# A change to a kernel

A Trainium2 kernel in raw Bass. Each change is traced through the code before it is run; then its result is given, and at the end why.

## The inputs

From the reference program:

~~~python
kernel_name = 'mk_recurrent_d1_jaxref_r8_1667d9'
~~~

The reference program's inputs, by name, type and shape:

~~~text
L0_attn_hidden_states: float32 [2, 1024, 256]
L0_attn_in_proj_w: float32 [1344, 256]
L0_attn_conv_w: float32 [768, 4]
L0_attn_conv_b: float32 [768]
L0_attn_dt_bias: float32 [64]
L0_attn_A_log: float32 [64]
L0_attn_D: float32 [64]
L0_attn_norm_w: float32 [512]
L0_attn_out_proj_w: float32 [256, 512]
L0_ffn_router_w: float32 [256, 8]
L0_ffn_gate_w: float32 [8, 256, 512]
L0_ffn_up_w: float32 [8, 256, 512]
L0_ffn_down_w: float32 [8, 512, 256]
~~~

## The kernel

This version passes the check below. Parts that the changes do not touch are left out, as marked.

~~~python
from contextlib import ExitStack
import concourse.bass as bass
import numpy as np
from concourse import mybir
FP32 = mybir.dt.float32
I32 = mybir.dt.int32
U32 = mybir.dt.uint32
ALU = mybir.AluOpType
ACT = mybir.ActivationFunctionType
AX = mybir.AxisListType
P = 128
BATCH, SEQ, DM = 2, 1024, 256
DIN, HEADS, HD, NST, KC = 512, 64, 8, 128, 4
EXPERTS, DFF = 8, 512
EPS = 1e-5
TOK = BATCH * SEQ
TILES = TOK // P
TB = SEQ // P
GT = 4
GROUPS = TILES // GT
GW = GT * P
QB = TB // GT
DK = DM // P
HB = DIN // P
XB = HB + 2
LEVELS = 7
SUF, NEXT = LEVELS - 1, LEVELS
SLOTS = NEXT + 1
XSLOTS = SUF + 1
KF = DFF // P
NT = TILES + EXPERTS - 1
WE = DK * DFF * 2 + KF * DM
RW = HEADS + EXPERTS
XW = DM + 2
FXN = 4
RING_A, RING_D = 3, 5
C_ID, C_SUM, C_ONE, C_TRI, C_SHIFT = 0, 1, SLOTS + 1, SLOTS + 2, SLOTS + 3
C_MASK = C_SHIFT + 1
C_REACH = C_MASK + LEVELS - 1
N_CONST = C_REACH + 4
V_BIAS, V_ALOG, V_D = 0, HEADS, 2 * HEADS
# ... lines 42 to 56 left out
def log1p_coefficients():
    cheb = np.polynomial.chebyshev.Chebyshev.interpolate(
        lambda u: np.log1p(u) / u, LOG1P_DEGREE, domain=[0, 1])
    power = cheb.convert(kind=np.polynomial.Polynomial, domain=[-1, 1], window=[-1, 1])
    return [float(c) for c in power(np.polynomial.Polynomial([0.5, 1.0])).coef]
BLOCKS = HB + XB
CUT = [0, 2, 5, 8]
CHUNKS = {"rank": (1, 0), "conv": (0, 1), "flush": (0, 0), "pair": (3, 0), "head": (1, 1), "norm": (0, 0),
          "mid": (0, 5), "turn": (2, 0), "tail": (1, 0)}
ORDER = [*range(HB, BLOCKS), *range(HB)]
def steps_of(first, last):
    cut = CUT + [BLOCKS]
# ... lines 69 to 85 left out
def schedule():
    first = [("conv", 0, i) for i in ORDER]
    steps = first[:3] + [("rank", 0, 0)] + first[3:] + [("flush", 0, ORDER[-1]), ("pair", 0, 0), ("head", 0, 0),
                                                        ("turn", 0, 0)]
    for b in range(BATCH):
        steps += steps_of(b * TB, b == BATCH - 1)
    out, place, a, d = [], {}, 3 * GROUPS, 0
    for kind, t, i in steps:
        place[kind, t, i] = (a, d)
        out.append((kind, t, i, a, d))
        a, d = a + CHUNKS[kind][0], d + CHUNKS[kind][1]
    return out, place, a, d
def mixer_moe_kernel(nc, x_in, w_main, w_dr, conv_c, head_v, norm_c, w_out, w_gate, w_up, w_down,
                     consts, out):
    STEPS, AT, A_END, D_END = schedule()
    FIRST = STEPS.index(("pair", 0, 0, *AT["pair", 0, 0]))
    A_P1 = 3 * GROUPS
    COEF = log1p_coefficients()
    x_dram = x_in.rearrange("(t p) d -> p t d", p=P)
    out_dram = out.rearrange("(t p) d -> p t d", p=P)
    xs_dram = nc.dram_tensor("x_by_expert", [NT * P, XW], FP32).ap()
    g_dram = nc.dram_tensor("gate_rows", [TOK + 1, DM], FP32).ap()
    o_dram = nc.dram_tensor("mixer_rows", [TOK, DM], FP32).ap()
    xs_tiles = xs_dram.rearrange("(t p) d -> p t d", p=P)
    g_tiles = g_dram[0:TOK, :].rearrange("(t p) d -> p t d", p=P)
    o_tiles = o_dram.rearrange("(t p) d -> p t d", p=P)
    with ExitStack() as ctx:
        def sb(name, cols, dt=FP32):
            return ctx.enter_context(nc.sbuf_tensor(name, [P, cols], dt))
        def sem(name):
            return ctx.enter_context(nc.semaphore(name))
        CONST = sb("CONST", N_CONST * P)[:, :].rearrange("p (m t) -> p m t", m=N_CONST)
        W_MAIN = sb("W_MAIN", DK * 2 * (DIN + P))[:, :].rearrange("p (k n) -> p k n", k=DK)
        W_DR = sb("W_DR", DK * RW)[:, :].rearrange("p (k n) -> p k n", k=DK)
        CONVC = sb("CONVC", XB * 5)[:, :].rearrange("p (b j) -> p b j", j=5)
        HEADV = sb("HEADV", 3 * HEADS)
        DPART = sb("DPART", 1)
        NORMC = sb("NORMC", HB)
        W_OUT = sb("W_OUT", HB * DM)[:, :].rearrange("p (b n) -> p b n", b=HB)
        DT = sb("DT", TILES * HEADS)
        DA = sb("DA", TILES * HEADS)
        PROB = sb("PROB", TILES)
        POS = sb("POS", TILES, U32)
        EXPERT_OF = sb("EXPERT_OF", NT + 1, I32)
        VARS = sb("VARS", TILES)
        RNORM = sb("RNORM", TILES)
        MHALF = sb("MHALF", TILES)
        EA = sb("EA", HEADS)
        ZERO = sb("ZERO", XW)[:, :]
        ARENA_COLS = 41740
        ARENA = sb("ARENA", ARENA_COLS)
        EARLY = 4
        WEXP_FLAT = ARENA[:, FXN * XW:FXN * XW + EXPERTS * WE]
        WEXP = WEXP_FLAT.rearrange("p (e c) -> p e c", e=EXPERTS)
        place = [0]
        def part(cols):
            at = place[0]
            place[0] += cols
            assert place[0] <= ARENA_COLS, place[0]
            return ARENA[:, at:at + cols]
        XNT = part(DK * TOK).rearrange("p (k t) -> p k t", k=DK)
        HIST = part(XB * (KC - 1)).rearrange("p (b j) -> p b j", b=XB)
        CARRY = part(XB * (KC - 1)).rearrange("p (b j) -> p b j", b=XB)
        CTERM = part(XB * (KC - 1)).rearrange("p (b j) -> p b j", b=XB)
        XBC, GATE = [], []
        for _ in range(2):
# ... lines 152 to 156 left out
        XS = [part(XSLOTS * DIN).rearrange("p (l c) -> p l c", l=XSLOTS) for _ in range(2)]
        E = part(SLOTS * P).rearrange("p (l c h) -> p l c h", l=SLOTS, c=2)
        ETOT = [part(P).rearrange("p (c h) -> p c h", c=2) for _ in range(2)]
        E2 = [part(XSLOTS * HEADS).rearrange("p (l h) -> p l h", l=XSLOTS) for _ in range(2)]
        GM = [part((LEVELS - 1) * P).rearrange("p (l t) -> p l t", l=LEVELS - 1) for _ in range(2)]
        GD = [part(2) for _ in range(2)]
        GJUNK = part(2 * P)
        W0 = [part(P) for _ in range(2)]
        W1 = [part(P) for _ in range(2)]
        ET = [part(DIN) for _ in range(2)]
        ETN = [part(P) for _ in range(2)]
        ETS = [part(P) for _ in range(2)]
        SPW, SPP = part(2 * HEADS), part(2 * HEADS)
        DAR = [part(4 * HEADS).rearrange("p (c r h) -> p c r h", c=2, r=2) for _ in range(2)]
        Y = [part(DIN).rearrange("p (b t) -> p b t", b=HB) for _ in range(2)]
        PR = part(DIN // 2)
        HG = [part(DIN).rearrange("p (b t) -> p b t", b=HB) for _ in range(2)]
        SQ = [part(DIN).rearrange("p (b t) -> p b t", b=HB) for _ in range(2)]
        S = part(DIN)
        S1 = part(DIN)
        BT = [part(P) for _ in range(2)]
        XT = [part(DIN) for _ in range(2)]
        O = [part(DM) for _ in range(2)]
        place[0] = conv_end
        X = part(TILES * XW).rearrange("p (t d) -> p t d", d=XW)
        XN = X
        XNS = [part(GT * DM).rearrange("p (c d) -> p c d", c=GT) for _ in range(2)]
        XTS = [part(GT * DM).rearrange("p (c k t) -> p c k t", c=GT, k=DK) for _ in range(2)]
        STATS = part(TILES * 6).rearrange("p (t s) -> p t s", t=TILES)
        MV = part(TILES * 2).rearrange("p (t s) -> p t s", t=TILES)
        VE = part(TILES)
        RS = part(TILES)
        DTR = part(TILES * RW)
        TE = TILES * EXPERTS
        SIG, R1, R2, HOT, RANK, TOTS = (part(TE) for _ in range(6))
        CUM = [part(TE), part(TE)]
        IOTA, IOTAF = part(EXPERTS), part(EXPERTS)
        IOTAT, IOTATF = part(NT * EXPERTS), part(NT * EXPERTS)
        FIRST_OF = part(TILES)
        CNTI, CNTS = part(EXPERTS).bitcast(I32), part(EXPERTS).bitcast(I32)
        CNTF, BASE128 = part(EXPERTS), part(EXPERTS)
        ENDS = [part(EXPERTS), part(EXPERTS)]
        LE = part(NT * EXPERTS)
        EXF = part(NT)
        POSF = part(TILES)
        IOTAK = part(TILES)
        place[0] = 0
        FX = [part(XW) for _ in range(FXN)]
        place[0] = FXN * XW + EXPERTS * WE
        FXT = [part(DM).rearrange("p (k t) -> p k t", k=DK) for _ in range(2)]
        FT = [part(DFF) for _ in range(2)]
        FG = [part(DFF) for _ in range(2)]
        FH = [part(DFF) for _ in range(2)]
        FHT = [part(DFF).rearrange("p (k t) -> p k t", k=KF) for _ in range(2)]
        TZ = [part(DM) for _ in range(2)]
        FY = [part(DM) for _ in range(2)]
        TOKENS = part(NT).bitcast(U32)
        IDX_SEEN = part(1)
        IDX = [part(1).bitcast(U32) for _ in range(2)]
        ZX = part(TILES * DM)
        ZO = part(TILES * DM)
        place[0] = 0
        ZF = part(TILES * DM)
        BANKS = [ctx.enter_context(nc.psum_tensor(f"BANK{i}", [P, 512], FP32)) for i in range(RING_A + RING_D)]
        BA, BD = BANKS[:RING_A], BANKS[RING_A:]
        def sems(names):
            return [sem(n) for n in names.split()]
        a_written, a_moved, d_written, d_moved = sems("a_written a_moved d_written d_moved")
        dve_chain, sp_chain = sems("dve_chain sp_chain")
        x_loaded = [sem(f"x_loaded{g}") for g in range(GROUPS)]
        ident_in, consts_in, w_loaded, iota_made, zero_made, slots_zeroed = sems(
            "ident_in consts_in w_loaded iota_made zero_made slots_zeroed")
# ... lines 229 to 238 left out
        o_stored = sems("o_stored0 o_stored1")
# ... lines 240 to 242 left out
        fy_stored = sem("fy_stored")
        fxt_full, fxt_ready, fg_full, fu_full, ft_ready, fa_ready, fh_ready, fht_full, fht_ready, fy_full = sems(
            "fxt_full fxt_ready fg_full fu_full ft_ready fa_ready fh_ready fht_full fht_ready fy_full")
        tz_ready, fy_ready, token_kept, idx_made = sems("tz_ready fy_ready token_kept idx_made")
        zx_loaded, zo_loaded, rn_var, rn_ready, zo_scaled, z_stored = sems(
            "zx_loaded zo_loaded rn_var rn_ready zo_scaled z_stored")
        zf_loaded = [sem(f"zf_loaded{g}") for g in range(GROUPS)]
        z_made, z_out = ([sem(f"{n}{g}") for g in range(GROUPS)] for n in ("z_made", "z_out"))
        block = ctx.enter_context(nc.Block())
        def ident():
            return CONST[:, C_ID, :]
        def odd(ap, lev):
            m = 1 << lev
            if len(ap.shape) == 2:
                return ap.rearrange("p (q o m) -> p q o m", o=2, m=m)[:, :, 1, :]
            return ap.rearrange("p b (q o m) -> p b q o m", o=2, m=m)[:, :, :, 1, :]
        BX, BG, BU, BH = ([BANKS[i], BANKS[4 + i]] for i in range(4))
        Z_CHUNKS = (LEVELS - 1) // 2
        OFF, NEW = Z_CHUNKS, Z_CHUNKS + 1
        def bank_of_a(n):
            return BA[n % RING_A]
        def bank_of_d(n):
            return BD[n % RING_D]
        def a_of(kind, t, j=0):
            return AT[kind, t, 0][0] + j + 1
        def d_of(kind, t, j=0):
            return AT[kind, t, 0][1] + j + 1
        def conv_of(q, i):
            return AT["conv", q, i][1] + 1
        def before(q, i):
            n = ORDER.index(i)
            return None if n == 0 or (q > 0 and n in CUT) else ORDER[n - 1]
        def nth_acc(q, i):
            return q * XB + i - HB + 1
        def nth_tanh(q, i):
            return q * BLOCKS + ORDER.index(i) + 1
        def cols_of(t):
            return slice((t % GT) * P, (t % GT + 1) * P)
        def heads_of(ap, t, n=1):
            return ap[:, t * HEADS:(t + n) * HEADS]
        def load_expert(e):
            signal = expert_loaded[e]
            nc.sync.dma_start(WEXP[:, e, 0:DK * DFF].rearrange("p (k n) -> p k n", k=DK),
                            w_gate[e].rearrange("(k p) n -> p k n", p=P)).then_inc(signal, 16)
            nc.sync.dma_start(WEXP[:, e, DK * DFF:2 * DK * DFF].rearrange("p (k n) -> p k n", k=DK),
                            w_up[e].rearrange("(k p) n -> p k n", p=P)).then_inc(signal, 16)
            nc.sync.dma_start(WEXP[:, e, 2 * DK * DFF:].rearrange("p (k n) -> p k n", k=KF),
                            w_down[e].rearrange("(k p) n -> p k n", p=P)).then_inc(signal, 16)
        @block.sync
        def _(sp):
            consts_dram = consts.rearrange("p (m t) -> p m t", m=N_CONST)
            for g in range(GROUPS):
                if g == 1:
                    sp.dma_start(CONST[:, 0:C_SUM, :], consts_dram[:, 0:C_SUM, :]).then_inc(ident_in, 16)
                    sp.dma_start(W_DR, w_dr.rearrange("(k p) n -> p k n", p=P)).then_inc(ident_in, 16)
                sp.dma_start(X[:, g * GT:(g + 1) * GT, 0:DM],
                             x_dram[:, g * GT:(g + 1) * GT, :]).then_inc(x_loaded[g], 16)
            sp.dma_start(CONST[:, C_SUM:, :], consts_dram[:, C_SUM:, :]).then_inc(consts_in, 16)
            sp.dma_start(HEADV[:, :], head_v[0:1, :].to_broadcast([P, 3 * HEADS])).then_inc(consts_in, 16)
            for r in range(2):
                sp.dma_start(DPART[r * HEADS:(r + 1) * HEADS, :],
                             head_v[:, V_D:V_D + HEADS].rearrange("o h -> h o")).then_inc(consts_in, 16)
            sp.dma_start(CONVC, conv_c.rearrange("p (b j) -> p b j", j=KC + 1)).then_inc(consts_in, 16)
            sp.dma_start(NORMC[:, :], norm_c).then_inc(consts_in, 16)
            sp.dma_start(W_OUT, w_out.rearrange("(b p) n -> p b n", p=P)).then_inc(consts_in, 16)
            sp.dma_start(W_MAIN, w_main.rearrange("(k p) n -> p k n", p=P)).then_inc(w_loaded, 16)
            sp.wait_ge(zero_made, 1)
            sp.dma_start(xs_tiles, ZERO.unsqueeze(1).to_broadcast([P, NT, XW])).then_inc(slots_zeroed, 16)
            for t in range(TILES):
                sp.wait_ge(a_moved, a_of("tail", t))
                sp.dma_start(o_tiles[:, t:t + 1, :], O[t % 2].unsqueeze(1)).then_inc(o_stored[t % 2], 16)
                if t == TB + GT:
                    sp.wait_ge(hg_ready, TB + GT)
                    sp.wait_ge(scattered, 16 * TILES)
                    for k in range(FXN):
                        sp.dma_start(FX[k].unsqueeze(1), xs_tiles[:, k:k + 1, :]).then_inc(fx_loaded[k], 16)
                    for e in range(EARLY):
                        load_expert(e)
            for par in range(2):
                sp.wait_ge(o_stored[par], 16 * (TILES // 2))
            for e in range(EARLY, EXPERTS):
                load_expert(e)
            def load_x(k, slot):
                sp.wait_ge(fh_ready, k - (FXN - 1))
                sp.dma_start(FX[slot].unsqueeze(1), xs_tiles[:, bass.ds(k, 1), :]).then_inc(fx_loaded[slot], 16)
            with sp.Fori(1, NT // FXN) as i:
                for slot in range(FXN):
                    load_x(i * FXN + slot, slot)
            for k in range(NT // FXN * FXN, NT):
                load_x(k, k % FXN)
            sp.wait_ge(fy_stored, 16 * NT)
            for g in range(GROUPS):
                sp.dma_start(ZF[:, g * GT * DM:(g + 1) * GT * DM].rearrange("p (t d) -> p t d", d=DM),
                             g_tiles[:, g * GT:(g + 1) * GT, :]).then_inc(zf_loaded[g], 16)
            for g in range(GROUPS):
                sp.wait_ge(z_out[g], 1)
                sp.dma_start(out_dram[:, g * GT:(g + 1) * GT, :],
                             ZX[:, g * GT * DM:(g + 1) * GT * DM].rearrange("p (t d) -> p t d", d=DM)).then_inc(z_stored, 16)
            sp.wait_ge(z_stored, 16 * GROUPS)
        @block.gpsimd
        def _(pool):
            nc.gpsimd.memset(ZERO[:, 0:DM], 0.0)
            nc.gpsimd.memset(ZERO[:, DM:DM + 1], float(TOK))
            nc.gpsimd.memset(ZERO[:, DM + 1:XW], 0.0).then_inc(zero_made, 1)
# ... lines 347 to 353 left out
            for g in range(GROUPS):
                pool.wait_ge(var_ready, g + 1)
                nc.gpsimd.tensor_tensor(out=RS[:, g * GT:(g + 1) * GT], in0=VE[:, g * GT:(g + 1) * GT],
                                        in1=MHALF[:, 0:GT], op=ALU.pow).then_inc(rstd_ready, 1)
            pool.wait_ge(routed, 1)
            pool.wait_ge(slots_zeroed, 16)
            pool.wait_ge(xn_kept, GROUPS)
            for t in range(TILES):
                pool.indirect_dma_start(
                    out=xs_dram, out_offset=bass.IndirectOffsetOnAxis(ap=POS[:, t:t + 1], axis=0),
                    in_=XN[:, t, :], in_offset=None).then_inc(scattered, 16)
            pool.wait_ge(scattered, 16 * TILES)
            pool.wait_ge(da_ready, 1)
            def sources(t):
                par = t % 2
                if t > 1:
                    pool.wait_ge(x_scaled, (t - 1) * XSLOTS)
                pool.wait_ge(a_moved, a_of("pair", t - par, 1))
                nc.gpsimd.tensor_tensor(
                    out=E2[par], in0=E[:, 0:XSLOTS, par, :],
                    in1=heads_of(DT, t).unsqueeze(1).to_broadcast([P, XSLOTS, HEADS]), op=ALU.mult).then_inc(e2_ready, 1)
                pool.wait_ge(e2_ready, t + 1)
                pool.wait_ge(a_moved, a_of("head", t))
                for slot in range(XSLOTS):
                    if t > 1:
                        chunk = slot // 2 if slot < SUF else NEW
                        pool.wait_ge(d_moved, d_of("mid", t - 2, chunk))
                    nc.gpsimd.tensor_tensor(
                        out=XS[par][:, slot, :].rearrange("p (a h) -> p a h", a=HD),
                        in0=E2[par][:, slot, :].unsqueeze(1).to_broadcast([P, HD, HEADS]),
                        in1=XT[par].rearrange("p (a h) -> p a h", a=HD), op=ALU.mult).then_inc(x_scaled, 1)
            def pool_step(kind, t, i, a, d):
                par = t % 2
                if kind == "head" and t == 0:
                    sources(0)
                if kind == "mid":
                    q, u = t // GT, t % TB
                    pool.wait_ge(a_moved, a_of("turn", t, 1))
                    if t > 1:
                        pool.wait_ge(hg_ready, t - 1)
                    nc.gpsimd.tensor_tensor(
                        out=Y[par], in0=XBC[q % 2][:, 0:HB, cols_of(t)],
                        in1=ETS[par].unsqueeze(1).to_broadcast([P, HB, P]), op=ALU.mult).then_inc(y0_ready, 1)
                    if t > 0:
                        pool.wait_ge(d_moved, d_of("mid", t - 1, NEW))
                    if u == 0:
                        zero = ZERO[:, 0:DM].unsqueeze(1).to_broadcast([P, DIN // DM, DM])
                        nc.gpsimd.tensor_tensor(out=S1.rearrange("p (r d) -> p r d", d=DM), in0=zero, in1=zero,
                                                op=ALU.add).then_inc(s1_ready, 1)
                    else:
                        nc.gpsimd.tensor_tensor(
                            out=S1.rearrange("p (a h) -> p a h", a=HD), in0=S.rearrange("p (a h) -> p a h", a=HD),
                            in1=ETOT[t // 2 % 2][:, par, :].unsqueeze(1).to_broadcast([P, HD, HEADS]),
                            op=ALU.mult).then_inc(s1_ready, 1)
                    if t + 1 < TILES:
                        sources(t + 1)
            for s in STEPS[FIRST:]:
                pool_step(*s)
            pool.wait_ge(rn_var, 1)
            nc.gpsimd.tensor_tensor(out=RNORM[:, :], in0=RNORM[:, :], in1=MHALF[:, :], op=ALU.pow).then_inc(rn_ready, 1)
# ... lines 414 to 416 left out
            for par in range(2):
                pool.wait_ge(o_stored[par], 16 * (TILES // 2))
            pool.dma_start(ZO.rearrange("p (t d) -> p t d", d=DM), o_tiles).then_inc(zo_loaded, 16)
            pool.dma_start(ZX.rearrange("p (t d) -> p t d", d=DM), x_dram).then_inc(zx_loaded, 16)
            def scatter_y(k, par):
                pool.wait_ge(token_kept, k + 1)
                nc.gpsimd.tensor_tensor(out=IDX[par], in0=TOKENS[:, bass.ds(k, 1)], in1=ZERO[:, 0:1].bitcast(U32),
                                        op=ALU.add).then_inc(idx_made, 1)
                pool.wait_ge(fy_ready, k + 5)
                if not (isinstance(k, int) and k == 0):
                    pool.wait_ge(fy_stored, k * 16)
                pool.wait_ge(idx_made, k + 1)
                nc.gpsimd.tensor_tensor(out=IDX_SEEN, in0=ZERO[:, 0:1], in1=ZERO[:, 0:1], op=ALU.add)
                pool.indirect_dma_start(
                    out=g_dram, out_offset=bass.IndirectOffsetOnAxis(ap=IDX[par], axis=0),
                    in_=FY[par], in_offset=None).then_inc(fy_stored, 16)
            HALF = NT // 4 * 2
            for k in range(2):
                scatter_y(k, k)
            with pool.Fori(1, HALF // 2) as i:
                for par in range(2):
                    scatter_y(i * 2 + par, par)
            pool.wait_ge(rn_ready, 1)
            pool.wait_ge(zo_loaded, 16)
            nc.gpsimd.tensor_tensor(
                out=ZO.rearrange("p (t d) -> p t d", d=DM), in0=ZO.rearrange("p (t d) -> p t d", d=DM),
                in1=RNORM[:, :].unsqueeze(2).to_broadcast([P, TILES, DM]), op=ALU.mult).then_inc(zo_scaled, 1)
            with pool.Fori(HALF // 2, (NT - 1) // 2) as i:
                for par in range(2):
                    scatter_y(i * 2 + par, par)
            scatter_y(NT - 1, 0)
            pool.wait_ge(zo_scaled, 1)
            pool.wait_ge(zx_loaded, 16)
            g = GROUPS - 1
            cols = slice(g * GT * DM, (g + 1) * GT * DM)
            pool.wait_ge(zf_loaded[g], 16)
            nc.gpsimd.tensor_tensor(out=ZF[:, cols], in0=ZF[:, cols], in1=ZO[:, cols], op=ALU.mult).then_inc(z_made[g], 1)
            pool.wait_ge(z_made[g], 1)
            nc.gpsimd.tensor_tensor(out=ZX[:, cols], in0=ZX[:, cols], in1=ZF[:, cols], op=ALU.add).then_inc(z_out[g], 1)
        @block.scalar
        def _(act):
            for g in range(GROUPS):
                par = g % 2
                for h in range(2):
# ... lines 461 to 463 left out
                    for c in range(2):
                        at = g * GW + (2 * h + c) * P
                        ins = nc.scalar.activation(
                            XNT[:, :, at:at + P],
                            BA[h][:, c * DM:(c + 1) * DM].rearrange("p (k t) -> p k t", k=DK), ACT.Copy)
                    ins.then_inc(a_moved, 1)
                nc.scalar.activation(XN[:, g * GT:(g + 1) * GT, 0:DM], XNS[par], ACT.Copy).then_inc(xn_kept, 1)
                act.wait_ge(a_written, g * 3 + 3)
                nc.scalar.activation(DTR[:, g * GT * RW:(g + 1) * GT * RW], BA[2][:, 0:GT * RW],
# ... lines 473 to 481 left out
            def conv_tanh(q, i):
                blk, bank = i - HB, bank_of_d(AT["conv", q, i][1])
                act.wait_ge(taps_done, nth_acc(q, i))
                nc.scalar.activation(bank[:, :], XBC[q % 2][:, blk, :], ACT.Tanh).then_inc(tanh_done, 1)
            def act_step(kind, t, i, a, d):
# ... lines 487 to 532 left out
                if kind == "turn":
                    if t > 1:
                        act.wait_ge(hg_ready, t - 1)
                    act.wait_ge(a_written, a + 1)
                    nc.scalar.activation(ET[par], bank_of_a(a)[:, :], ACT.Exp).then_inc(a_moved, 1)
                    act.wait_ge(a_written, a + 2)
                    bank = bank_of_a(a + 1)
                    nc.scalar.activation(BT[par], bank[:, 0:P], ACT.Copy)
                    nc.scalar.activation(ETN[par], bank[:, P:2 * P], ACT.Copy)
                    nc.scalar.activation(ETS[par], bank[:, 2 * P:3 * P], ACT.Identity,
                                         bias=DPART[:, 0:1]).then_inc(a_moved, 1)
                if kind == "norm":
                    act.wait_ge(hg_ready, t + 1)
                    if t > 1:
                        act.wait_ge(a_moved, a_of("tail", t - 2))
                    nc.scalar.activation(SQ[par], HG[par], ACT.Square).then_inc(sq_made, 1)
                if kind == "tail":
                    act.wait_ge(a_written, a + 1)
                    if t > 1:
                        act.wait_ge(o_stored[par], 16 * (t // 2))
                    nc.scalar.activation(VARS[:, t:t + 1], bank_of_a(a)[:, DM:DM + 1], ACT.Copy)
                    nc.scalar.activation(O[par], bank_of_a(a)[:, 0:DM], ACT.Copy).then_inc(a_moved, 1)
# ... lines 555 to 566 left out
            def gate(k, par):
                act.wait_ge(fg_full, k + 1)
                nc.scalar.activation(FT[par], BG[par][:, :], ACT.Tanh, scale=0.5)
                nc.scalar.activation(FG[par], BG[par][:, :], ACT.Copy).then_inc(ft_ready, 1)
            def turned(k, par):
                act.wait_ge(fxt_full, k + 1)
                nc.scalar.activation(FXT[par], BX[par][:, 0:DM].rearrange("p (k t) -> p k t", k=DK),
                                     ACT.Copy).then_inc(fxt_ready, 1)
            def hidden(k, par):
                act.wait_ge(fht_full, k + 1)
                nc.scalar.activation(FHT[par], BH[par][:, :].rearrange("p (k t) -> p k t", k=KF),
                                     ACT.Copy).then_inc(fht_ready, 1)
            def output(k, par):
                act.wait_ge(fy_full, k + 1)
                nc.scalar.activation(TZ[par], BX[par][:, DM:2 * DM], ACT.Tanh, scale=0.5).then_inc(tz_ready, 1)
# ... lines 582 to 620 left out
            def bank_a(n):
                pe.wait_ge(a_moved, n - RING_A + 1)
                return bank_of_a(n)
            def bank_d(n):
                if n >= RING_D:
                    pe.wait_ge(d_moved, n - RING_D + 1)
                return bank_of_d(n)
# ... lines 628 to 720 left out
            def turn(k, par, slot, loads):
                pe.wait_ge(fx_loaded[slot], loads)
                pe.wait_ge(fy_ready, k + 1)
                for j in range(DK):
                    ins = nc.tensor.transpose(BX[par][:, j * P:(j + 1) * P], FX[slot][:, j * P:(j + 1) * P], ident())
                ins.then_inc(fxt_full, 1)
            def gate_up(k, par):
                e = pe.value_load(EXPERT_OF[0:1, bass.ds(k, 1)], min_val=0, max_val=EXPERTS - 1)
                pe.wait_ge(experts_in, e + 1)
                pe.wait_ge(fxt_ready, k + 1)
                for at, bank, full in ((0, BG[par], fg_full), (DK * DFF, BU[par], fu_full)):
                    for j in range(DK):
                        ins = nc.tensor.matmul(bank[:, :], lhsT=FXT[par][:, j, :],
                                               rhs=WEXP_FLAT[:, bass.ds(e * WE + (at + j * DFF), DFF)],
                                               start=(j == 0), stop=(j == DK - 1))
                    ins.then_inc(full, 1)
            def hidden(k, par):
                pe.wait_ge(fh_ready, k + 1)
                for j in range(KF):
                    ins = nc.tensor.transpose(BH[par][:, j * P:(j + 1) * P], FH[par][:, j * P:(j + 1) * P], ident())
                ins.then_inc(fht_full, 1)
            def down(k, par):
                e = pe.value_load(EXPERT_OF[0:1, bass.ds(k, 1)], min_val=0, max_val=EXPERTS - 1)
                pe.wait_ge(fht_ready, k + 1)
                for j in range(KF):
                    ins = nc.tensor.matmul(BX[par][:, DM:2 * DM], lhsT=FHT[par][:, j, :],
                                           rhs=WEXP_FLAT[:, bass.ds(e * WE + (2 * DK * DFF + j * DM), DM)],
                                           start=(j == 0), stop=(j == KF - 1))
                ins.then_inc(fy_full, 1)
# ... lines 750 to 770 left out
        def _(dve):
            chain = [0]
            def link(ins):
                chain[0] += 1
                ins.then_inc(dve_chain, 1)
                dve.wait_ge(dve_chain, chain[0])
            def tt(out, a, b, op):
                return nc.vector.tensor_tensor(out=out, in0=a, in1=b, op=op)
# ... lines 779 to 803 left out
            def by_expert(ap):
                return ap.rearrange("p (t e) -> p t e", e=EXPERTS)
            def over_tiles(ap):
                return ap.unsqueeze(1).to_broadcast([P, TILES, EXPERTS])
            def over_experts(ap):
                return ap.unsqueeze(2).to_broadcast([P, TILES, EXPERTS])
# ... lines 810 to 887 left out
            SOFTPLUS = LOG1P_DEGREE + 4
            def first_softplus(n):
                if n == 0:
                    dve.wait_ge(u_ready, 1)
                    dve.wait_ge(ea_ready, 2)
                for k in range(FIRST_SP * n, min(FIRST_SP * (n + 1), 2 * SOFTPLUS)):
                    softplus(k // SOFTPLUS * 2, k % SOFTPLUS)
            FIRST_SP = 4
            def carry(q):
                for j in range(KC - 1):
                    n = KC - 1 - j
                    w = CONVC[:, :, j:j + 1].to_broadcast([P, XB, n])
                    to = CARRY if j == 0 else CTERM[:, :, 0:n]
                    if j > 1:
                        dve.wait_ge(carry_chain, q // QB * 5 + 2 * j - 1)
                    tt(to, HIST[:, :, j:], w, ALU.mult).then_inc(carry_chain, 1)
                    if j > 0:
                        dve.wait_ge(carry_chain, q // QB * 5 + 2 * j)
                        tt(CARRY[:, :, 0:n], CARRY[:, :, 0:n], to, ALU.add).then_inc(carry_chain, 1)
# ... lines 907 to 924 left out
            def conv_silu(q, i):
                bank = bank_of_d(AT["conv", q, i][1])
                dve.wait_ge(tanh_done, nth_tanh(q, i))
                if i < HB:
                    half, other, to = GATE[q % 2][:, i, :], bank[:, :], GATE[q % 2][:, i, :]
                else:
                    half, other, to = bank[:, :], XBC[q % 2][:, i - HB, :], XBC[q % 2][:, i - HB, :]
                nc.vector.scalar_tensor_tensor(out=to, in0=half, scalar=1.0, in1=other,
                                               op0=ALU.add, op1=ALU.mult).then_inc(d_moved, 1)
            def dve_step(kind, t, i, a, d):
# ... lines 935 to 964 left out
                if kind == "mid":
                    dve.wait_ge(a_moved, a_of("turn", t, 1))
                    def z_of(lev):
                        at = ((lev - 1) % 2) * HB * 64
                        return bank_of_d(d + (lev - 1) // 2)[:, at:at + HB * 64].rearrange("p (b n) -> p b n", b=HB)
                    def scale(lev):
                        if lev == 0:
                            pairs = XBC[q % 2][:, 0:HB, cols_of(t)].rearrange("p b (q o) -> p b q o", o=2)[:, :, :, 0]
                            decay = ETN[par].rearrange("p (q o) -> p q o", o=2)[:, :, 0]
                            tt(PR.rearrange("p (b q) -> p b q", b=HB), pairs,
                               decay.unsqueeze(1).to_broadcast([P, HB, 64]), ALU.mult).then_inc(p_chain, 1)
                            return
                        if lev % 2 == 1:
                            dve.wait_ge(d_written, d + lev // 2 + 1)
                        z = z_of(lev)
                        tt(z, z, ET[par][:, (lev - 1) * 64:lev * 64].unsqueeze(1).to_broadcast([P, HB, 64]),
                           ALU.mult).then_inc(p_chain, 1)
# ... lines 982 to 1003 left out
                    P_TILE, Y_TILE = LEVELS + 1, (LEVELS + 1) // 2
# ... lines 1005 to 1016 left out
                    dve.wait_ge(p_chain, (t + 1) * P_TILE)
                    tt(Y[par], Y[par], z, ALU.add).then_inc(d_moved, 1)
                    dve.wait_ge(d_written, d + NEW + 1)
                    dve.wait_ge(s1_ready, t + 1)
                    tt(S, bank_of_d(d + NEW)[:, :], S1, ALU.add).then_inc(d_moved, 1)
                    dve.wait_ge(d_moved, d + NEW)
                    dve.wait_ge(d_moved, conv_of(q, HB - 1))
                    if t > 1:
                        dve.wait_ge(a_moved, a_of("tail", t - 2))
                        dve.wait_ge(sq_made, t - 1)
                    tt(HG[par], Y[par], GATE[q % 2][:, :, cols_of(t)], ALU.mult).then_inc(hg_ready, 1)
            for n, s in enumerate(STEPS):
                dve_step(*s)
                if 3 < n < FIRST:
                    first_softplus(n - 4)
            dve.wait_ge(a_moved, A_END)
            nc.vector.tensor_scalar(RNORM[:, :], VARS[:, :], 16 * 0.25 / DIN, 16 * EPS, ALU.mult, ALU.add).then_inc(rn_var, 1)
            dve.sem_inc(fy_ready, 4)
            def expert_half(k, par, slot):
                dve.wait_ge(ft_ready, k + 1)
                nc.vector.scalar_tensor_tensor(out=FG[par], in0=FT[par], scalar=1.0, in1=FG[par],
                                               op0=ALU.add, op1=ALU.mult).then_inc(fa_ready, 1)
                nc.vector.tensor_copy(TOKENS[:, bass.ds(k, 1)], FX[slot][:, DM:DM + 1]).then_inc(token_kept, 1)
                dve.wait_ge(fu_full, k + 1)
                dve.wait_ge(fa_ready, k + 1)
                nc.vector.scalar_tensor_tensor(out=FH[par], in0=BU[par][:, :], scalar=FX[slot][:, DM + 1:XW], in1=FG[par],
                                               op0=ALU.mult, op1=ALU.mult).then_inc(fh_ready, 1)
            def expert_output(k, par):
                dve.wait_ge(tz_ready, k + 1)
                if not isinstance(k, int) or k >= 2:
                    dve.wait_ge(fy_stored, (k - 1) * 16)
                nc.vector.scalar_tensor_tensor(out=FY[par], in0=TZ[par], scalar=1.0, in1=BX[par][:, DM:2 * DM],
                                               op0=ALU.add, op1=ALU.mult).then_inc(fy_ready, 1)
            expert_half(0, 0, 0)
            expert_half(1, 1, 1)
            for k in range(2, 2 + FXN):
                expert_half(k, k % 2, k % FXN)
                expert_output(k - 2, k % 2)
            with dve.Fori(1, (NT - 3) // FXN) as i:
                for j in range(FXN):
                    expert_half(i * FXN + (2 + j), j % 2, (2 + j) % FXN)
                    expert_output(i * FXN + j, j % 2)
            expert_half(NT - 1, 0, (NT - 1) % FXN)
            for k in range(NT - 3, NT):
                expert_output(k, k % 2)
            dve.wait_ge(zx_loaded, 16)
            dve.wait_ge(zo_scaled, 1)
            for g in range(GROUPS - 1):
                cols = slice(g * GT * DM, (g + 1) * GT * DM)
                dve.wait_ge(zf_loaded[g], 16)
                tt(ZF[:, cols], ZF[:, cols], ZO[:, cols], ALU.mult).then_inc(z_made[g], 1)
                dve.wait_ge(z_made[g], 1)
                tt(ZX[:, cols], ZX[:, cols], ZF[:, cols], ALU.add).then_inc(z_out[g], 1)
def kernel(**inputs):
    import concourse.bacc as bacc
    from concourse.bass_utils import run_bass_kernel_spmd
    def get(name):
        return np.ascontiguousarray(inputs[name])
    def by_p(a):
        return a.reshape(HEADS, HD, *a.shape[1:]).swapaxes(0, 1).reshape(a.shape)
    w_in = get("L0_attn_in_proj_w")
    gate, x, bc, dt = w_in[:DIN], w_in[DIN:2 * DIN], w_in[2 * DIN:2 * DIN + 2 * NST], w_in[2 * DIN + 2 * NST:]
    conv = np.concatenate([get("L0_attn_conv_w"), get("L0_attn_conv_b")[:, None]], axis=1)
    conv = np.concatenate([by_p(conv[:DIN]), conv[DIN:]])
    arrays = {
        "x": get("L0_attn_hidden_states").reshape(TOK, DM),
        "w_main": np.concatenate([by_p(gate), by_p(x), bc]).T,
        "w_dr": np.concatenate([dt.T, get("L0_ffn_router_w")], axis=1),
        "conv_c": conv.reshape(XB, P, KC + 1).transpose(1, 0, 2).reshape(P, XB * (KC + 1)),
        "head_v": np.concatenate([get("L0_attn_dt_bias"), get("L0_attn_A_log"), get("L0_attn_D")])[None],
        "norm_c": by_p(get("L0_attn_norm_w")).reshape(HB, P).T,
        "w_out": by_p(get("L0_attn_out_proj_w").T),
        "w_gate": get("L0_ffn_gate_w"),
        "w_up": get("L0_ffn_up_w"),
        "w_down": get("L0_ffn_down_w"),
        "consts": constant_matrices().reshape(P, N_CONST * P),
    }
    arrays = {n: np.ascontiguousarray(a) for n, a in arrays.items()}
    nc = bacc.Bacc("TRN2", target_bir_lowering=False, num_devices=1)
    args = [nc.dram_tensor(f"in_{n}", a.shape, FP32, kind="ExternalInput").ap() for n, a in arrays.items()]
    out = nc.dram_tensor("out_0_dram", [TOK, DM], FP32, kind="ExternalOutput").ap()
    mixer_moe_kernel(nc, *args, out)
    r = run_bass_kernel_spmd(nc, [{f"in_{n}": a for n, a in arrays.items()}], core_ids=[0])
    return r.results[0]["out_0_dram"].reshape(BATCH, SEQ, DM)
~~~

## The check

Each version is built for the chip and then run in the instruction-level simulator with its race detector on. The run must end, and the outputs must be finite and agree with the reference within bounds. A version can fail by a data race, a semaphore race, a deadlock, NaN or inf, wrong values, a read of memory that it has not written, or a refusal by the build. The simulator fills memory that was never written with NaN and refuses most reads of bytes that still belong to an earlier tile.

## Change 1, to the kernel above

~~~diff
--- before.py
+++ after.py
@@ -32,6 +32,8 @@
 WE = DK * DFF * 2 + KF * DM
 RW = HEADS + EXPERTS
 XW = DM + 2
+OW = DM + 1
+ZW = OW + DM
 FXN = 4
 RING_A, RING_D = 3, 5
 C_ID, C_SUM, C_ONE, C_TRI, C_SHIFT = 0, 1, SLOTS + 1, SLOTS + 2, SLOTS + 3
@@ -102,13 +104,11 @@
     A_P1 = 3 * GROUPS
     COEF = log1p_coefficients()
     x_dram = x_in.rearrange("(t p) d -> p t d", p=P)
-    out_dram = out.rearrange("(t p) d -> p t d", p=P)
     xs_dram = nc.dram_tensor("x_by_expert", [NT * P, XW], FP32).ap()
-    g_dram = nc.dram_tensor("gate_rows", [TOK + 1, DM], FP32).ap()
-    o_dram = nc.dram_tensor("mixer_rows", [TOK, DM], FP32).ap()
+    z_dram = nc.dram_tensor("final_rows", [TOK + 1, DM], FP32).ap()
+    o_dram = nc.dram_tensor("mixer_rows", [TOK + 1, ZW], FP32).ap()
     xs_tiles = xs_dram.rearrange("(t p) d -> p t d", p=P)
-    g_tiles = g_dram[0:TOK, :].rearrange("(t p) d -> p t d", p=P)
-    o_tiles = o_dram.rearrange("(t p) d -> p t d", p=P)
+    o_tiles = o_dram[0:TOK, :].rearrange("(t p) d -> p t d", p=P)
     with ExitStack() as ctx:
         def sb(name, cols, dt=FP32):
             return ctx.enter_context(nc.sbuf_tensor(name, [P, cols], dt))
@@ -127,8 +127,6 @@
         PROB = sb("PROB", TILES)
         POS = sb("POS", TILES, U32)
         EXPERT_OF = sb("EXPERT_OF", NT + 1, I32)
-        VARS = sb("VARS", TILES)
-        RNORM = sb("RNORM", TILES)
         MHALF = sb("MHALF", TILES)
         EA = sb("EA", HEADS)
         ZERO = sb("ZERO", XW)[:, :]
@@ -176,7 +174,7 @@
         S1 = part(DIN)
         BT = [part(P) for _ in range(2)]
         XT = [part(DIN) for _ in range(2)]
-        O = [part(DM) for _ in range(2)]
+        O = [part(OW) for _ in range(2)]
         place[0] = conv_end
         X = part(TILES * XW).rearrange("p (t d) -> p t d", d=XW)
         XN = X
@@ -211,12 +209,11 @@
         TZ = [part(DM) for _ in range(2)]
         FY = [part(DM) for _ in range(2)]
         TOKENS = part(NT).bitcast(U32)
-        IDX_SEEN = part(1)
-        IDX = [part(1).bitcast(U32) for _ in range(2)]
-        ZX = part(TILES * DM)
-        ZO = part(TILES * DM)
-        place[0] = 0
-        ZF = part(TILES * DM)
+        ZG = [part(ZW) for _ in range(FXN)]
+        RV = [part(1) for _ in range(FXN)]
+        RN = [part(1) for _ in range(FXN)]
+        GATED = [part(DM) for _ in range(2)]
+        PROD = [part(DM) for _ in range(2)]
         BANKS = [ctx.enter_context(nc.psum_tensor(f"BANK{i}", [P, 512], FP32)) for i in range(RING_A + RING_D)]
         BA, BD = BANKS[:RING_A], BANKS[RING_A:]
         def sems(names):
@@ -240,14 +237,12 @@
         expert_loaded = [sem(f"expert_loaded{e}") for e in range(EXPERTS)]
         experts_in = sem("experts_in")
         fx_loaded = [sem(f"fx_loaded{i}") for i in range(FXN)]
-        fy_stored = sem("fy_stored")
         fxt_full, fxt_ready, fg_full, fu_full, ft_ready, fa_ready, fh_ready, fht_full, fht_ready, fy_full = sems(
             "fxt_full fxt_ready fg_full fu_full ft_ready fa_ready fh_ready fht_full fht_ready fy_full")
-        tz_ready, fy_ready, token_kept, idx_made = sems("tz_ready fy_ready token_kept idx_made")
-        zx_loaded, zo_loaded, rn_var, rn_ready, zo_scaled, z_stored = sems(
-            "zx_loaded zo_loaded rn_var rn_ready zo_scaled z_stored")
-        zf_loaded = [sem(f"zf_loaded{g}") for g in range(GROUPS)]
-        z_made, z_out = ([sem(f"{n}{g}") for g in range(GROUPS)] for n in ("z_made", "z_out"))
+        tz_ready, fy_ready, token_kept, prod_made, z_made = sems("tz_ready fy_ready token_kept prod_made z_made")
+        rows_made, rn_var, rn_ready, z_stored = sems("rows_made rn_var rn_ready z_stored")
+        zg_loaded = [sem(f"zg_loaded{i}") for i in range(FXN)]
+        z_scattered = sems("z_scattered0 z_scattered1")
         block = ctx.enter_context(nc.Block())
         def ident():
             return CONST[:, C_ID, :]
@@ -308,9 +303,12 @@
             sp.dma_start(W_MAIN, w_main.rearrange("(k p) n -> p k n", p=P)).then_inc(w_loaded, 16)
             sp.wait_ge(zero_made, 1)
             sp.dma_start(xs_tiles, ZERO.unsqueeze(1).to_broadcast([P, NT, XW])).then_inc(slots_zeroed, 16)
+            sp.dma_start(o_dram[0:TOK, OW:ZW], x_in).then_inc(rows_made, 16)
+            sp.dma_start(o_dram[TOK:TOK + 1, 0:OW], ZERO[0:1, 0:OW]).then_inc(rows_made, 16)
+            sp.dma_start(o_dram[TOK:TOK + 1, OW:ZW], ZERO[0:1, 0:DM]).then_inc(rows_made, 16)
             for t in range(TILES):
                 sp.wait_ge(a_moved, a_of("tail", t))
-                sp.dma_start(o_tiles[:, t:t + 1, :], O[t % 2].unsqueeze(1)).then_inc(o_stored[t % 2], 16)
+                sp.dma_start(o_tiles[:, t:t + 1, 0:OW], O[t % 2].unsqueeze(1)).then_inc(o_stored[t % 2], 16)
                 if t == TB + GT:
                     sp.wait_ge(hg_ready, TB + GT)
                     sp.wait_ge(scattered, 16 * TILES)
@@ -330,14 +328,11 @@
                     load_x(i * FXN + slot, slot)
             for k in range(NT // FXN * FXN, NT):
                 load_x(k, k % FXN)
-            sp.wait_ge(fy_stored, 16 * NT)
+            for par in range(2):
+                sp.wait_ge(z_scattered[par], 16 * ((NT + 1 - par) // 2))
+            rows = TOK // GROUPS
             for g in range(GROUPS):
-                sp.dma_start(ZF[:, g * GT * DM:(g + 1) * GT * DM].rearrange("p (t d) -> p t d", d=DM),
-                             g_tiles[:, g * GT:(g + 1) * GT, :]).then_inc(zf_loaded[g], 16)
-            for g in range(GROUPS):
-                sp.wait_ge(z_out[g], 1)
-                sp.dma_start(out_dram[:, g * GT:(g + 1) * GT, :],
-                             ZX[:, g * GT * DM:(g + 1) * GT * DM].rearrange("p (t d) -> p t d", d=DM)).then_inc(z_stored, 16)
+                sp.dma_start(out[g * rows:(g + 1) * rows, :], z_dram[g * rows:(g + 1) * rows, :]).then_inc(z_stored, 16)
             sp.wait_ge(z_stored, 16 * GROUPS)
         @block.gpsimd
         def _(pool):
@@ -409,50 +404,35 @@
                         sources(t + 1)
             for s in STEPS[FIRST:]:
                 pool_step(*s)
-            pool.wait_ge(rn_var, 1)
-            nc.gpsimd.tensor_tensor(out=RNORM[:, :], in0=RNORM[:, :], in1=MHALF[:, :], op=ALU.pow).then_inc(rn_ready, 1)
             for e in range(EXPERTS):
                 pool.wait_ge(expert_loaded[e], 3 * 16)
                 pool.sem_inc(experts_in, 1)
             for par in range(2):
                 pool.wait_ge(o_stored[par], 16 * (TILES // 2))
-            pool.dma_start(ZO.rearrange("p (t d) -> p t d", d=DM), o_tiles).then_inc(zo_loaded, 16)
-            pool.dma_start(ZX.rearrange("p (t d) -> p t d", d=DM), x_dram).then_inc(zx_loaded, 16)
-            def scatter_y(k, par):
+            pool.wait_ge(rows_made, 16 * 3)
+            def gather_rows(k):
                 pool.wait_ge(token_kept, k + 1)
-                nc.gpsimd.tensor_tensor(out=IDX[par], in0=TOKENS[:, bass.ds(k, 1)], in1=ZERO[:, 0:1].bitcast(U32),
-                                        op=ALU.add).then_inc(idx_made, 1)
-                pool.wait_ge(fy_ready, k + 5)
-                if not (isinstance(k, int) and k == 0):
-                    pool.wait_ge(fy_stored, k * 16)
-                pool.wait_ge(idx_made, k + 1)
-                nc.gpsimd.tensor_tensor(out=IDX_SEEN, in0=ZERO[:, 0:1], in1=ZERO[:, 0:1], op=ALU.add)
+                if k >= FXN:
+                    pool.wait_ge(z_made, k - FXN + 1)
                 pool.indirect_dma_start(
-                    out=g_dram, out_offset=bass.IndirectOffsetOnAxis(ap=IDX[par], axis=0),
-                    in_=FY[par], in_offset=None).then_inc(fy_stored, 16)
-            HALF = NT // 4 * 2
-            for k in range(2):
-                scatter_y(k, k)
-            with pool.Fori(1, HALF // 2) as i:
-                for par in range(2):
-                    scatter_y(i * 2 + par, par)
-            pool.wait_ge(rn_ready, 1)
-            pool.wait_ge(zo_loaded, 16)
-            nc.gpsimd.tensor_tensor(
-                out=ZO.rearrange("p (t d) -> p t d", d=DM), in0=ZO.rearrange("p (t d) -> p t d", d=DM),
-                in1=RNORM[:, :].unsqueeze(2).to_broadcast([P, TILES, DM]), op=ALU.mult).then_inc(zo_scaled, 1)
-            with pool.Fori(HALF // 2, (NT - 1) // 2) as i:
-                for par in range(2):
-                    scatter_y(i * 2 + par, par)
-            scatter_y(NT - 1, 0)
-            pool.wait_ge(zo_scaled, 1)
-            pool.wait_ge(zx_loaded, 16)
-            g = GROUPS - 1
-            cols = slice(g * GT * DM, (g + 1) * GT * DM)
-            pool.wait_ge(zf_loaded[g], 16)
-            nc.gpsimd.tensor_tensor(out=ZF[:, cols], in0=ZF[:, cols], in1=ZO[:, cols], op=ALU.mult).then_inc(z_made[g], 1)
-            pool.wait_ge(z_made[g], 1)
-            nc.gpsimd.tensor_tensor(out=ZX[:, cols], in0=ZX[:, cols], in1=ZF[:, cols], op=ALU.add).then_inc(z_out[g], 1)
+                    out=ZG[k % FXN], out_offset=None, in_=o_dram,
+                    in_offset=bass.IndirectOffsetOnAxis(ap=TOKENS[:, k:k + 1], axis=0)).then_inc(zg_loaded[k % FXN], 16)
+            def inverse_norm(k):
+                pool.wait_ge(rn_var, k + 1)
+                nc.gpsimd.tensor_tensor(out=RN[k % FXN], in0=RV[k % FXN], in1=MHALF[:, 0:1],
+                                        op=ALU.pow).then_inc(rn_ready, 1)
+            def scatter_z(k):
+                pool.wait_ge(z_made, k + 1)
+                pool.indirect_dma_start(
+                    out=z_dram, out_offset=bass.IndirectOffsetOnAxis(ap=TOKENS[:, k:k + 1], axis=0),
+                    in_=FY[k % 2], in_offset=None).then_inc(z_scattered[k % 2], 16)
+            for k in range(NT + 2):
+                if k < NT:
+                    gather_rows(k)
+                if 0 < k <= NT:
+                    inverse_norm(k - 1)
+                if k > 1:
+                    scatter_z(k - 2)
         @block.scalar
         def _(act):
             for g in range(GROUPS):
@@ -550,8 +530,7 @@
                     act.wait_ge(a_written, a + 1)
                     if t > 1:
                         act.wait_ge(o_stored[par], 16 * (t // 2))
-                    nc.scalar.activation(VARS[:, t:t + 1], bank_of_a(a)[:, DM:DM + 1], ACT.Copy)
-                    nc.scalar.activation(O[par], bank_of_a(a)[:, 0:DM], ACT.Copy).then_inc(a_moved, 1)
+                    nc.scalar.activation(O[par], bank_of_a(a)[:, 0:OW], ACT.Copy).then_inc(a_moved, 1)
             act.wait_ge(taps_halved, 1)
             for s in STEPS[:3]:
                 act_step(*s)
@@ -1029,44 +1008,40 @@
                 dve_step(*s)
                 if 3 < n < FIRST:
                     first_softplus(n - 4)
-            dve.wait_ge(a_moved, A_END)
-            nc.vector.tensor_scalar(RNORM[:, :], VARS[:, :], 16 * 0.25 / DIN, 16 * EPS, ALU.mult, ALU.add).then_inc(rn_var, 1)
             dve.sem_inc(fy_ready, 4)
             def expert_half(k, par, slot):
                 dve.wait_ge(ft_ready, k + 1)
                 nc.vector.scalar_tensor_tensor(out=FG[par], in0=FT[par], scalar=1.0, in1=FG[par],
                                                op0=ALU.add, op1=ALU.mult).then_inc(fa_ready, 1)
-                nc.vector.tensor_copy(TOKENS[:, bass.ds(k, 1)], FX[slot][:, DM:DM + 1]).then_inc(token_kept, 1)
+                nc.vector.tensor_copy(TOKENS[:, k:k + 1], FX[slot][:, DM:DM + 1]).then_inc(token_kept, 1)
                 dve.wait_ge(fu_full, k + 1)
                 dve.wait_ge(fa_ready, k + 1)
                 nc.vector.scalar_tensor_tensor(out=FH[par], in0=BU[par][:, :], scalar=FX[slot][:, DM + 1:XW], in1=FG[par],
                                                op0=ALU.mult, op1=ALU.mult).then_inc(fh_ready, 1)
+            def row_variance(k):
+                dve.wait_ge(zg_loaded[k % FXN], 16 * (k // FXN + 1))
+                nc.vector.tensor_scalar(RV[k % FXN], ZG[k % FXN][:, DM:OW], 16 * 0.25 / DIN, 16 * EPS,
+                                        ALU.mult, ALU.add).then_inc(rn_var, 1)
             def expert_output(k, par):
+                slot = k % FXN
                 dve.wait_ge(tz_ready, k + 1)
-                if not isinstance(k, int) or k >= 2:
-                    dve.wait_ge(fy_stored, (k - 1) * 16)
-                nc.vector.scalar_tensor_tensor(out=FY[par], in0=TZ[par], scalar=1.0, in1=BX[par][:, DM:2 * DM],
+                nc.vector.scalar_tensor_tensor(out=GATED[par], in0=TZ[par], scalar=1.0, in1=BX[par][:, DM:2 * DM],
                                                op0=ALU.add, op1=ALU.mult).then_inc(fy_ready, 1)
-            expert_half(0, 0, 0)
-            expert_half(1, 1, 1)
-            for k in range(2, 2 + FXN):
-                expert_half(k, k % 2, k % FXN)
-                expert_output(k - 2, k % 2)
-            with dve.Fori(1, (NT - 3) // FXN) as i:
-                for j in range(FXN):
-                    expert_half(i * FXN + (2 + j), j % 2, (2 + j) % FXN)
-                    expert_output(i * FXN + j, j % 2)
-            expert_half(NT - 1, 0, (NT - 1) % FXN)
-            for k in range(NT - 3, NT):
-                expert_output(k, k % 2)
-            dve.wait_ge(zx_loaded, 16)
-            dve.wait_ge(zo_scaled, 1)
-            for g in range(GROUPS - 1):
-                cols = slice(g * GT * DM, (g + 1) * GT * DM)
-                dve.wait_ge(zf_loaded[g], 16)
-                tt(ZF[:, cols], ZF[:, cols], ZO[:, cols], ALU.mult).then_inc(z_made[g], 1)
-                dve.wait_ge(z_made[g], 1)
-                tt(ZX[:, cols], ZX[:, cols], ZF[:, cols], ALU.add).then_inc(z_out[g], 1)
+                dve.wait_ge(rn_ready, k + 1)
+                dve.wait_ge(fy_ready, k + 5)
+                nc.vector.scalar_tensor_tensor(out=PROD[par], in0=ZG[slot][:, 0:DM], scalar=RN[slot], in1=GATED[par],
+                                               op0=ALU.mult, op1=ALU.mult).then_inc(prod_made, 1)
+                if k > 1:
+                    dve.wait_ge(z_scattered[par], 16 * (k // 2))
+                dve.wait_ge(prod_made, k + 1)
+                tt(FY[par], PROD[par], ZG[slot][:, OW:ZW], ALU.add).then_inc(z_made, 1)
+            for k in range(NT + 2):
+                if k < NT:
+                    expert_half(k, k % 2, k % FXN)
+                if 0 < k <= NT:
+                    row_variance(k - 1)
+                if k > 1:
+                    expert_output(k - 2, k % 2)
 def kernel(**inputs):
     import concourse.bacc as bacc
     from concourse.bass_utils import run_bass_kernel_spmd
~~~

### Trace

1. The diff, hunk by hunk.
   - Constants: OW = 257, ZW = 513.
   - DRAM: `g_dram` becomes `z_dram` [2049, 256]; `o_dram` grows to [2049, 513].
   - SBUF: VARS and RNORM go; `O` is 257 wide; ZX, ZO, ZF and IDX become ZG, RV, RN, GATED, PROD.
   - Semaphores: fy_stored, zx/zo/zf_loaded, zo_scaled, z_out and idx_made go; rows_made, zg_loaded[4], z_scattered[2] and prod_made come; z_made is now one semaphore.
   - SP: three DMAs fill `o_dram`, wider `O` stores, a DRAM-to-DRAM finish.
   - Pool: gather, pow and scatter per tile.
   - ACT: one copy of 257 columns.
   - DVE: the `A_END` wait goes; the expert loop is unrolled with a row variance.

2. Space. NT = 23 and WE = 3072. The expert arena starts at 4·258 + 8·3072 = 25608. FXT, FT, FG, FH, FHT, TZ and FY reach 31240, TOKENS 31263, ZG 33315, RV and RN 33323, GATED 33835, PROD 34347. The old ZO ended at 39458, so the limit of 41740 is not near. `O` adds only two columns to the mixer half.

3. Are all bytes of `o_dram` written before the gather? Columns 0:257 of rows 0..2047 come from the `O` stores, columns 257:513 from `x_in`, and row 2048 from ZERO. SP passes `zero_made` first. Pool waits on both `o_stored` semaphores at 128 and on `rows_made` at 48, the full total of three DMAs. `ZERO[0:1, 0:OW]` includes column DM, which holds 2048.0 rather than zero. It becomes the variance of the padding row: positive, so the power −0.5 is finite. The row stays harmless.

4. `O[par]` copies bank columns 0:257. Column 256 is the one that `VARS` read before, so PE has written it. The result 16·0.25/DIN·v + 16·EPS now goes through RV. `MHALF[:, 0:1]` is the buffer already used at width GT. The output x + o·rn·gate keeps the old formula, and each token sits in one expert slot.

5. Pool against DVE by hand.
   - Trip 0: DVE half(0), token_kept 1; Pool gather(0).
   - Trip 1: DVE half(1), then variance(0) on zg_loaded[0] ≥ 16, rn_var 1; Pool gather(1), then pow(0), rn_ready 1.
   - Trip 2: DVE half(2), variance(1), output(0) on rn_ready 1, z_made 1; Pool gather(2), pow(1), scatter(0) on z_made 1.
   - Trip 4: Pool gather(4) needs z_made 1, present from trip 2. DVE output(2) needs z_scattered[0] ≥ 16, from Pool trip 2.
   - Trip 24: output(22) needs z_scattered[0] ≥ 176, eleven earlier even scatters.

   SP at the end expects 16·12 and 16·11, which match the 12 even and 11 odd tiles. No cycle appears. PE's `turn` wait on fy_ready still sees 4 + k.

6. Can two DMAs meet one semaphore wait? Gather(k) waits for z_made k−3, which DVE raises after waiting for gather(k−4), so each zg_loaded has one DMA in flight. Scatter(k) waits for z_made k+1, raised after z_scattered[par] covered scatter(k−2). One in flight there too, as the Trainium skill's DMA page asks with its one semaphore per in-flight slot.

7. Buffer reuse. ZG[k%4] is refilled after z_made k−3, so its reader is done. RN is rewritten by Pool after that same wait. RV(k) follows DVE's wait on rn_ready k−1, beyond pow(k−4). PROD(k) follows rn_ready k+1; Pool issues pow(k) after passing scatter(k−2)'s wait for z_made k−1, so the older reader has finished. GATED is protected by the prod_made wait of k−2. FY waits for its scatter.

8. Arena overlays. ZG covers part of the former ETN, ETS, SPW, SPP, DAR and Y area, about where ZX was, and its DMAs follow the same `o_stored` waits. PROD touches the old `HG`; DVE writes it after rn_ready, hence after Pool's `o_stored` waits. TOKENS lies over the old ETN, but ft_ready follows ACT's and PE's mixer work.

9. The removed `dve.wait_ge(a_moved, A_END)` also stood before `dve.sem_inc(fy_ready, 4)`, which lets PE `turn(0)` write BANKS[0]. Can ACT still be reading that bank? The last tail's index is A_END−1. The visible counts give 12 + 24 + 16 + 32 + 16 = 100 plus the rank chunks, taking pair once per two tiles. With 1, 4, 8 or 16 rank chunks the last tail lies in bank 1 or 2. Earlier A chunks precede norm(15) on ACT if tail(14) does, and tail(15) on PE has to consume that norm. `steps_of` and PE's tail lines are left out, so this stays a residual risk. BANKS[4] is read by DVE before HG(15), which PE's last tail depends on.

10. The old `pool.wait_ge(fy_stored, k * 16)` also serialised all scatters. Now scatter(k) and scatter(k+1) may overlap, since output(k+1) waits only for scatter(k−1). Real tokens are distinct rows. Padding in both tiles names row 2048, and the skill's DMA page gives no order between DMAs of one queue. Does it matter? Padding has a zero weight, so FH, GATED and PROD are zero, FY adds the zeros that `ZERO[0:1, 0:DM]` put in row 2048, and every such write stores the same zeros. `z_dram` row 2048 is never read: SP copies rows 0:2048 only. Values are safe. Formally it is an unordered write-write overlap in data-dependent rows, and a detector resolving those rows could report it.

11. Operand legality. The gather goes to SBUF on Pool's queue, Pool touches no PSUM, and DVE's first operation has one PSUM input. All two-input operations start at partition 0. Unrolled `TOKENS[:, k:k + 1]` is written by DVE under token_kept before the gather and the later scatter read it.

12. Weighing. Counts, reuse and initialisation close. The riskiest new access is the overlapping scatter on row 2048, followed by the early fy_ready release. The first writes identical unread zeros, with final readers closed by `sp.wait_ge(z_scattered[par], ...)`. The forecast is a pass, with a data race as the main alternative.

Verdict before the run: it passes the check (chance of passing: 63 in 100).

### Result

The version failed with a data race.

~~~text
RaceCondition: Single-core race (core 0)
WRITE(final_rows) without proper synchronization with prior op WRITE(final_rows) that updates z_scattered1 to 160, but this WRITE only waited on z_scattered1 >= 144. Both are SDMA packets (numbered per (queue, engine) ring, over the whole run, in the order their producers registered them): prior is packets on SWDGE queue 0 (qPoolDynamic) engines 11,12,13,14,15 (#57 on engine 0); current is packets on SWDGE queue 0 (qPoolDynamic) engines 0,1,2,3,4,5,6,7,8,9,10,11,12,13,14,15 (#59 on engine 0): the two DMAs spray these bytes over their engines differently (or the simulator does not know which en [cut]
Prior Instruction I-875 :  PL DMACopy out=[dt.float32@final_rows_set:[[256, 2049], [1, 256]]] in=[dt.float32@ARENA_set+30984:[[41740, 128], [1, 256]], dt.uint32@ARENA_set+31259:[[41740, 128], [1, 1]], R[Pool_last_index_873]] queue=qPoolDynamic mode=Copy oob_is_err=True cce_op=AluOpType.bypass single_packet=False ant_dge_precooked=False  update:S[z_scattered1]+=16
Current Instruction I-886 :  PL DMACopy out=[dt.float32@final_rows_set:[[256, 2049], [1, 256]]] in=[dt.float32@ARENA_set+30728:[[41740, 128], [1, 256]], dt.uint32@ARENA_set+31260:[[41740, 128], [1, 1]], R[Pool_last_index_884]] queue=qPoolDynamic mode=Copy oob_is_err=True cce_op=AluOpType.bypass single_packet=False ant_dge_precooked=False  update:S[z_scattered0]+=16
~~~

## Trying a fix

Step 10 found this. I-875 is scatter(19), raising `z_scattered1` to 160; I-886 is scatter(20), covered only to 144, scatter(17). The message is cut after "which en". Scatter(k) must wait for scatter(k-1) on the other parity's semaphore.

~~~diff
--- before.py
+++ after.py
@@ -424,4 +424,6 @@
             def scatter_z(k):
                 pool.wait_ge(z_made, k + 1)
+                if k > 0:
+                    pool.wait_ge(z_scattered[(k - 1) % 2], 16 * ((k + 1) // 2))
                 pool.indirect_dma_start(
                     out=z_dram, out_offset=bass.IndirectOffsetOnAxis(ap=TOKENS[:, k:k + 1], axis=0),
~~~

Scatter(20) now waits for `z_scattered1` at 160, exactly scatter(19), and by induction all writes to `z_dram` are ordered. The next increment of the awaited semaphore belongs to scatter(k+1), issued after the wait, and the awaited DMA is already issued, so neither a semaphore race nor a cycle appears. The report came late in the loop, so a pass is likely. Chance of passing: 90 in 100.

The patched version passed the check.

The run confirms that the added wait closes the reported race and that no second fault fails the check; the patched version was not run on a chip. It cures the fault by ordering every scatter behind the one before it. This gives up the overlap of neighbouring scatters, including pairs that share no row. A wait in `expert_output` before `tt(FY[par], ...)` could order them too.

## Why change 1 failed

Two DMAs that may write the same bytes need the later issue to be ordered after the completion of the earlier. The Trainium skill's DMA page gives the reason: the ordering a kernel author has is the completion semaphore, and placing both on the same queue is no substitute. Before the change, `pool.wait_ge(fy_stored, k * 16)` supplied that order.

By the code only the checker objects: unused slots yield zeros in both writes, and SP copies only rows 0 to 2047, so the added wait restores the order without changing a value that is read. That real tokens name distinct rows rests on lines left out, which fill their index column. The program was not run on a chip.

The trace in hindsight. Step 10 reached the exact place: "Formally it is an unordered write-write overlap in data-dependent rows, and a detector resolving those rows could report it." Its finding of equal, unread zeros holds, but does not bear on the race check. The false step is the forecast in step 12: it kept a data race as the main alternative, yet let value safety outweigh it.

The printed code was enough: `float(TOK)` in every unused slot, one wait per parity in `expert_output`, and two scatters that may be in flight. The message names `final_rows` but no row; that the shared row is 2048 follows from this code.

Step 8 names the old buffers under `ZG`, `PROD` and `TOKENS`, although their offsets depend on unprinted sizes, so those overlays are not shown by the printed lines. Step 9's early `fy_ready` release is untouched by the repair, and the patched version passed with it.

To carry over. When a wait that covers all earlier scatters is replaced by waits that cover only some of them, list the rows that the scatters left unordered can share, padding rows included. An unordered overlap fails the race check even if both writes store the same unread zeros.
